# A change to a kernel

A Trainium2 kernel in Tile. Each change is traced through the code before it is run; then its result is given, and at the end why.

## The inputs

The reference program's inputs, by name, type and shape:

~~~text
x: float32 [8, 512, 256]
itok_B_0_7: int32 [8]
condB_tauraws: float32 [8]
cond_256: float32 [8, 64]
condB_bn2: float32 [8]
cond_1024: float32 [8, 256]
L0_cond_weight: float32 [8, 256, 256]
L0_cond_bias: float32 [8, 256]
L0_attn_Wq: float32 [256, 256]
L0_attn_Wk: float32 [256, 256]
L0_attn_Wv: float32 [256, 256]
L0_attn_Wo: float32 [256, 256]
L0_attn_G1: float32 [256, 16]
L0_attn_G2: float32 [16, 256]
L0_attn_gamma: float32 [256]
L0_attn_beta: float32 [256]
L0_attn_theta: float32 [16, 1, 16]
L0_cond2_tau_ctx: float32 []
L0_cond2_Wg: float32 [256, 512]
L0_cond2_bg: float32 [256]
L0_cond2_Wn1: float32 [64, 256]
L0_cond2_bn1: float32 [64]
L0_cond2_Wsoma: float32 [256, 256]
L0_cond2_bsoma: float32 [256]
L0_cond2_Wtemp: float32 [256, 256]
L0_cond2_btemp: float32 [256]
L0_cond2_Wout: float32 [256, 256]
L0_cond2_gamma: float32 [256]
L0_cond2_beta: float32 [256]
L0_ffn_w_gate: float32 [1024, 256]
L0_ffn_w_up: float32 [1024, 256]
L0_ffn_w_down: float32 [256, 1024]
~~~

## The kernel

This version passes the check below.

~~~python
from contextlib import ExitStack
import concourse.bass as bass
import concourse.tile as tile
from concourse import mybir
from concourse.masks import make_identity
from concourse._compat import with_exitstack
F32 = mybir.dt.float32
BF = mybir.dt.bfloat16
I32 = mybir.dt.int32
AF = mybir.ActivationFunctionType
ALU = mybir.AluOpType
AX = mybir.AxisListType
P = 128
EPS = 1e-5
MAGIC = 12582912.0
TWO_PI_1 = 6.28125
TWO_PI_2 = 0.001934051513671875
TWO_PI_3 = 1.2556659146e-06
INV_TWO_PI = 0.15915494309189535
HALF_PI = 1.5707963267948966
PI_BELOW = 3.1415925
@with_exitstack
def adaln_attn_ffn_kernel(ctx: ExitStack, tc: tile.TileContext, a: dict, out: bass.AP):
    nc = tc.nc
    x = a["x"]
    B, T, C = x.shape
    NT = T // P
    KC = C // P
    NS = a["weightT"].shape[0]
    H, HD = 16, 16
    NG = 4
    D = a["blend"].shape[0]
    HN = a["wn1T"].shape[1]
    INNER = a["w_gateT"].shape[1]
    KI = INNER // P
    cp = ctx.enter_context(tc.tile_pool(name="const", bufs=1))
    ps = ctx.enter_context(tc.tile_pool(name="ps", bufs=5, space=bass.MemoryType.PSUM))
    ps_e = ctx.enter_context(tc.tile_pool(name="ps_e", bufs=1, space=bass.MemoryType.PSUM))
    ps_o = ctx.enter_context(tc.tile_pool(name="ps_o", bufs=1, space=bass.MemoryType.PSUM))
    p1 = ctx.enter_context(tc.tile_pool(name="p1", bufs=1))
    p2 = ctx.enter_context(tc.tile_pool(name="p2", bufs=2))
    p3 = ctx.enter_context(tc.tile_pool(name="p3", bufs=3))
    def bank(name, dtype=F32):
        return ps.tile([P, 512 if dtype == F32 else 1024], dtype, tag="ps", name=name)
    ident = cp.tile([P, P], F32, name="ident")
    make_identity(nc, ident)
    ident_bf = cp.tile([P, P], BF, name="ident_bf")
    nc.vector.tensor_copy(ident_bf, ident)
    ones = cp.tile([P, P], F32, name="ones")
    nc.vector.memset(ones, 1.0)
    eps_col = cp.tile([P, 1], F32, name="eps_col")
    nc.vector.memset(eps_col, EPS)
    tri = cp.tile([P, P], F32, name="tri")
    nc.gpsimd.affine_select(
        out=tri, in_=ones, pattern=[[1, P]], compare_op=ALU.is_ge, fill=0.0, base=0, channel_multiplier=-1
    )
    bdmask = cp.tile([P, 4 * HD], F32, name="bdmask")
    nc.vector.memset(bdmask, 0.0)
    for j in range(4):
        nc.vector.memset(bdmask[32 * j : 32 * (j + 1), j * HD : (j + 1) * HD], 1.0)
    sid_t = cp.tile([1, B], I32, name="sid_t")
    nc.sync.dma_start(sid_t, a["sid"].rearrange("(o n) -> o n", o=1))
    def load_input(b):
        xs = p2.tile([P, NT, C], F32, tag="x", name=f"x_{b}")
        nc.sync.dma_start(xs, x[b].rearrange("(t p) c -> p t c", p=P))
        sid = nc.sync.value_load(sid_t[0:1, b : b + 1], min_val=0, max_val=NS - 1)
        wt = p2.tile([P, KC, C], F32, tag="wt", name=f"wt_{b}")
        nc.sync.dma_start(
            wt,
            a["weightT"].rearrange("s (k p) o -> s p k o", p=P)[bass.ds(sid, 1)].rearrange("s p k o -> (s p) k o"),
        )
        bt = p2.tile([P, KC], F32, tag="bt", name=f"bt_{b}")
        nc.sync.dma_start(bt, a["biasT"][bass.ds(sid, 1)].rearrange("s p k -> (s p) k"))
        return xs, wt, bt
    first_input = load_input(0)
    def load_w(name, src, pool=cp, tag=None, eng=nc.scalar):
        rows, cols = src.shape
        t = pool.tile([P, rows // P, cols], F32, tag=tag or name, name=name)
        eng.dma_start(t, src.rearrange("(k p) n -> p k n", p=P))
        return t
    def load_row(name, src):
        t = cp.tile([P, src.shape[0]], F32, name=name)
        nc.scalar.dma_start(t, src.partition_broadcast(P))
        return t
    theta_c = cp.tile([P, NG], F32, name="theta_c")
    nc.scalar.dma_start(theta_c, a["theta_c"])
    wdup = {}
    for n in ("wq", "wk"):
        raw = load_w(n + "_raw", a[n], p2, "gate")
        t = cp.tile([P, KC, H, 2, HD], F32, name=n + "_d")
        for e in range(2):
            nc.gpsimd.tensor_copy(t[:, :, :, e, :], raw.rearrange("p k (h d) -> p k h d", d=HD))
        wdup[n] = t.rearrange("p k h e d -> p k (h e d)")
    wv = load_w("wv", a["wv"])
    wo = load_w("wo", a["wo"])
    g1 = load_w("g1", a["g1"])
    g2 = cp.tile([HD, C], F32, name="g2")
    nc.scalar.dma_start(g2, a["g2"])
    gamma_a = load_row("gamma_a", a["gamma_a"])
    beta_a = load_row("beta_a", a["beta_a"])
    cs = cp.tile([P, NG, T], F32, name="cs")
    pos = p1.tile([P, T], F32, tag="h1", name="pos")
    nc.gpsimd.iota(pos, pattern=[[1, T]], base=0, channel_multiplier=0, allow_small_or_imprecise_dtypes=True)
    row_i = p1.tile([P, 1], I32, tag="row_i", name="row_i")
    nc.gpsimd.iota(row_i, pattern=[[0, 1]], base=0, channel_multiplier=1)
    nc.vector.tensor_scalar(row_i, row_i, 16, None, ALU.bitwise_and)
    is_cos = p1.tile([P, 1], F32, tag="is_cos", name="is_cos")
    nc.vector.tensor_scalar(is_cos, row_i, -1.0 / 16.0, 1.0, ALU.mult, ALU.add)
    quarter = p1.tile([P, 1], F32, tag="quarter", name="quarter")
    nc.vector.tensor_scalar(quarter, is_cos, 0.25, None, ALU.mult)
    half_pi = p1.tile([P, 1], F32, tag="half_pi", name="half_pi")
    nc.vector.tensor_scalar(half_pi, is_cos, HALF_PI, None, ALU.mult)
    for g in range(NG):
        ang = p2.tile([P, T], F32, tag="kT", name=f"ang_{g}")
        nc.vector.tensor_scalar(ang, pos, theta_c[:, g : g + 1], None, ALU.mult)
        turns = p2.tile([P, T], F32, tag="qT", name=f"turns_{g}")
        nc.vector.tensor_scalar(turns, ang, INV_TWO_PI, quarter, ALU.mult, ALU.add)
        nc.vector.tensor_scalar(turns, turns, MAGIC, -MAGIC, ALU.add, ALU.add)
        for part in (TWO_PI_1, TWO_PI_2, TWO_PI_3):
            nc.vector.scalar_tensor_tensor(ang, turns, -part, ang, ALU.mult, ALU.add)
        nc.vector.tensor_scalar(ang, ang, half_pi, PI_BELOW, ALU.add, ALU.min)
        nc.vector.tensor_scalar(ang, ang, -PI_BELOW, None, ALU.max)
        nc.scalar.activation(cs[:, g, :], ang, AF.Sin)
    vz_bufs = []
    for i in range(2):
        vz = cp.tile([P, NT, H // 2, 4, HD], F32, name=f"vz{i}")
        nc.gpsimd.memset(vz, 0.0)
        vz_bufs.append(vz)
    def chunk(t):
        return slice(t * P, (t + 1) * P)
    def layer_stats(src, mv_row):
        st = p3.tile([P, nc.vector.BN_STATS_DIM], F32, tag="bn", name="bn")
        nc.vector.bn_stats(st, src)
        nc.vector.bn_aggr(mv_row, st)
    def layer_rstd(mv, name):
        r = p2.tile([P, NT], F32, tag="rstd", name=name)
        nc.scalar.activation(r, mv[:, :, 1], AF.Sqrt, bias=eps_col)
        nc.vector.reciprocal(r, r)
        return r
    def attention(b, xs, wt, bt, done):
        xT = p1.tile([P, KC, T], F32, tag="xog", name=f"xT_{b}")
        for k in range(KC):
            pt = bank(f"pxT_{b}_{k}")
            for t in range(NT):
                nc.tensor.transpose(pt[:, chunk(t)], xs[:, t, chunk(k)], ident)
            nc.scalar.copy(xT[:, k, :], pt)
        yT = p1.tile([P, KC, T], F32, tag="yT", name=f"yT_{b}")
        for o in range(KC):
            py = bank(f"py_{b}_{o}")
            for k in range(KC):
                nc.tensor.matmul(py, wt[:, k, chunk(o)], xT[:, k, :], start=k == 0, stop=k == KC - 1)
            nc.scalar.activation(yT[:, o, :], py, AF.Identity, bias=bt[:, o : o + 1])
        nc.gpsimd.tensor_add(xs, xs, beta_a.unsqueeze(1).to_broadcast([P, NT, C]))
        vz = vz_bufs[b % 2]
        for t in range(0, NT, 2):
            pv = bank(f"pv_{b}_{t}").rearrange("p (t c) -> p t c", t=2)
            for u in range(2):
                for k in range(KC):
                    nc.tensor.matmul(
                        pv[:, u, :], yT[:, k, chunk(t + u)], wv[:, k, :], start=k == 0, stop=k == KC - 1
                    )
            for u in range(2):
                nc.scalar.copy(vz[:, t + u, :, 0:4:3, :], pv[:, u, :].rearrange("p (a e d) -> p a e d", e=2, d=HD))
        yield
        aT = p1.tile([P, KC, T], F32, tag="aT", name=f"aT_{b}")
        for g in range(NG):
            qk = []
            for n in ("wk", "wq"):
                pq = bank(f"p{n}_{b}_{g}")
                for k in range(KC):
                    nc.tensor.matmul(pq, wdup[n][:, k, chunk(g)], yT[:, k, :], start=k == 0, stop=k == KC - 1)
                sg = p2.tile([P, T], F32, tag="sg", name=f"sg{n}_{b}_{g}")
                nc.scalar.activation(sg, pq, AF.Sigmoid)
                nc.vector.tensor_mul(sg, pq, sg)
                dst = p2.tile([P, T], F32, tag=n[1] + "T", name=f"{n[1]}T_{b}_{g}")
                nc.gpsimd.tensor_mul(dst, sg, cs[:, g, :])
                qk.append(dst)
            kT, qT = qk
            pk = bank(f"pk_{b}_{g}")[:, : (NT - 1) * P]
            for c in range(NT - 1):
                nc.tensor.transpose(pk[:, chunk(c)], kT[:, chunk(c)], ident)
            kt = p2.tile([P, (NT - 1) * P], F32, tag="kt", name=f"kt_{b}_{g}")
            nc.scalar.copy(kt, pk)
            pst = bank(f"pst_{b}_{g}")[:, : (NT - 1) * 64].rearrange("p (c f) -> p c f", f=64)
            for c in range(NT - 1):
                nc.tensor.matmul(
                    pst[:, c, :], kt[:, chunk(c)], vz[:, c, 2 * g : 2 * g + 2, 0:4:3, :], start=True, stop=True
                )
            st = p2.tile([P, NT - 1, 64], F32, tag="st", name=f"st_{b}_{g}")
            nc.vector.tensor_mul(st, pst, bdmask.unsqueeze(1).to_broadcast([P, NT - 1, 64]))
            for c in range(1, NT - 1):
                nc.gpsimd.tensor_add(st[:, c, :], st[:, c, :], st[:, c - 1, :])
            if g % 2 == 0:
                po = ps_o.tile([P, T], F32, tag="po", name=f"po_{b}_{g}")
            for hh in range(2):
                pe = ps_e.tile([P, 2, T], F32, tag="pe", name=f"pe_{b}_{g}_{hh}")
                for c in range(NT):
                    for e in range(2):
                        r = slice(32 * (2 * hh + e), 32 * (2 * hh + e) + 32)
                        nc.tensor.matmul(pe[:, e, chunk(c)], kT[r, chunk(c)], qT[r, chunk(c)], start=True, stop=True)
                et = p2.tile([P, 2 * NT, P], F32, tag="et", name=f"et_{b}_{g}_{hh}")
                nc.vector.tensor_mul(
                    et,
                    pe.rearrange("p e (c n) -> p (e c) n", n=P),
                    tri.unsqueeze(1).to_broadcast([P, 2 * NT, P]),
                )
                q0 = 32 * (2 * (g % 2) + hh)
                for c in range(NT):
                    dst = po[q0 : q0 + 32, chunk(c)]
                    if c:
                        nc.tensor.matmul(
                            dst, st[:, c - 1, 32 * hh : 32 * hh + 32], qT[:, chunk(c)], start=True, stop=False
                        )
                    for e in range(2):
                        nc.tensor.matmul(
                            dst,
                            vz[:, c, 2 * g + hh, 2 * e : 2 * e + 2, :].rearrange("p e d -> p (e d)"),
                            et[:, e * NT + c, :],
                            start=c == 0 and e == 0,
                            stop=e == 1,
                        )
            if g % 2 == 1:
                nc.scalar.copy(aT[:, g // 2, :], po)
            yield
        pg = bank(f"pg_{b}")
        for k in range(KC):
            nc.tensor.matmul(pg[:HD, :], g1[:, k, :], yT[:, k, :], start=k == 0, stop=k == KC - 1)
        g1T = p1.tile([HD, T], F32, tag="g1T", name=f"g1T_{b}")
        nc.scalar.copy(g1T, pg[:HD, :])
        og = p1.tile([P, NT, C], F32, tag="xog", name=f"og_{b}")
        mv = p2.tile([P, NT, 2], F32, tag="mv", name=f"mv_{b}")
        for t in range(0, NT, 2):
            pgt = bank(f"pgt_{b}_{t}").rearrange("p (t c) -> p t c", t=2)
            for u in range(2):
                nc.tensor.matmul(pgt[:, u, :], g1T[:, chunk(t + u)], g2, start=True, stop=True)
            gate = p2.tile([P, 2, C], F32, tag="gate", name=f"gate_{b}_{t}")
            nc.scalar.activation(gate, pgt, AF.Sigmoid)
            pw = bank(f"pw_{b}_{t}").rearrange("p (t c) -> p t c", t=2)
            for u in range(2):
                for k in range(KC):
                    nc.tensor.matmul(
                        pw[:, u, :], aT[:, k, chunk(t + u)], wo[:, k, :], start=k == 0, stop=k == KC - 1
                    )
            nc.vector.tensor_mul(og[:, t : t + 2, :], pw, gate)
            for u in range(2):
                layer_stats(og[:, t + u, :], mv[:, t + u, :])
            yield
        rstd = layer_rstd(mv, f"rstd_a{b}")
        x2 = p2.tile([P, NT, C], F32, tag="x2", name=f"x2_{b}")
        for t in range(NT):
            nc.vector.scalar_tensor_tensor(
                og[:, t, :], og[:, t, :], mv[:, t, 0:1], gamma_a, ALU.subtract, ALU.mult
            )
            nc.vector.scalar_tensor_tensor(
                x2[:, t, :], og[:, t, :], rstd[:, t : t + 1], xs[:, t, :], ALU.mult, ALU.add
            )
        done.append(x2)
    w = {}
    def setup_cond2():
        for n in ("wgT", "wn1T", "wsomaT", "wtempT", "woutT"):
            w[n] = load_w(n, a[n], eng=nc.gpsimd)
        for n in ("bg", "gamma_c", "beta_c"):
            w[n] = load_row(n, a[n])
        w["wn2"] = cp.tile([HN + 1, D], F32, name="wn2")
        nc.gpsimd.dma_start(w["wn2"][:HN, :], a["wn2T"])
        nc.gpsimd.dma_start(w["wn2"][HN : HN + 1, :], a["bn2"].rearrange("(o d) -> o d", o=1))
        w["bn1"] = cp.tile([HN, 1], F32, name="bn1")
        nc.gpsimd.dma_start(w["bn1"], a["bn1"].rearrange("(p o) -> p o", o=1))
        for n in ("bsoma", "btemp"):
            w[n] = cp.tile([P, KC], F32, name=n)
            nc.gpsimd.dma_start(w[n], a[n])
        def softplus(tau, shape, name):
            e = p1.tile(shape, F32, tag=name + "_e", name=name + "_e")
            nc.vector.scalar_tensor_tensor(e, tau, -1.0, tau, ALU.mult, ALU.max)
            nc.scalar.activation(e, e, AF.Exp, scale=-1.0)
            nc.scalar.activation(e, e, AF.Ln, bias=1.0)
            sp = cp.tile(shape, F32, name=name)
            nc.vector.scalar_tensor_tensor(sp, tau, 0.0, e, ALU.max, ALU.add)
            return sp
        tau = p1.tile([P, D + 1], F32, tag="tau", name="tau")
        nc.gpsimd.dma_start(tau, a["taus"].partition_broadcast(P))
        tau_d = p1.tile([D, 1], F32, tag="tau_d", name="tau_d")
        nc.gpsimd.dma_start(tau_d, a["taus"][:D].rearrange("(p o) -> p o", o=1))
        sp = softplus(tau, [P, D + 1], "sp")
        nsp = cp.tile([P, D + 1], F32, name="nsp")
        nc.vector.tensor_scalar(nsp, sp, -1.0, None, ALU.mult)
        sp_d = softplus(tau_d, [D, 1], "sp_d")
        nsp_d = cp.tile([D, 1], F32, name="nsp_d")
        nc.vector.tensor_scalar(nsp_d, sp_d, -1.0, None, ALU.mult)
        w["alpha"] = cp.tile([P, 1], F32, name="alpha")
        nc.scalar.activation(w["alpha"], nsp[:, D : D + 1], AF.Exp)
        lag = p1.tile([P, P], F32, tag="lag", name="lag")
        nc.gpsimd.iota(lag, pattern=[[1, P]], base=0, channel_multiplier=-1, allow_small_or_imprecise_dtypes=True)
        nc.vector.tensor_scalar(lag, lag, 0.0, None, ALU.max)
        w["decay"] = cp.tile([P, D, P], F32, name="decay")
        for d in range(D):
            nc.scalar.activation(w["decay"][:, d, :], lag, AF.Exp, scale=nsp[:, d : d + 1])
        nc.gpsimd.tensor_mul(w["decay"], w["decay"], tri.unsqueeze(1).to_broadcast([P, D, P]))
        left = p1.tile([P, 1], F32, tag="left", name="left")
        nc.gpsimd.iota(left, pattern=[[0, 1]], base=P - 1, channel_multiplier=-1, allow_small_or_imprecise_dtypes=True)
        w["tail"] = cp.tile([P, D], F32, name="tail")
        nc.vector.tensor_scalar(w["tail"], nsp[:, :D], left, None, ALU.mult)
        nc.scalar.activation(w["tail"], w["tail"], AF.Exp)
        ahead = p1.tile([D, P], F32, tag="ahead", name="ahead")
        nc.gpsimd.iota(ahead, pattern=[[1, P]], base=1, channel_multiplier=0, allow_small_or_imprecise_dtypes=True)
        w["head"] = cp.tile([D, P], F32, name="head")
        nc.scalar.activation(w["head"], ahead, AF.Exp, scale=nsp_d)
        w["over"] = cp.tile([D, 1], F32, name="over")
        nc.scalar.activation(w["over"], nsp_d, AF.Exp, scale=float(P))
        bw = cp.tile([P, D, C], F32, name="bw")
        nc.gpsimd.dma_start(
            bw.rearrange("p d c -> p (d c)"), a["blend"].rearrange("d c -> (d c)").partition_broadcast(P)
        )
        red = p1.tile([P, C], F32, tag="red", name="red")
        nc.vector.tensor_reduce(red, bw.rearrange("p d c -> p c d"), AX.X, ALU.max)
        nc.vector.tensor_sub(bw, bw, red.unsqueeze(1).to_broadcast([P, D, C]))
        nc.scalar.activation(bw, bw, AF.Exp)
        nc.vector.tensor_reduce(red, bw.rearrange("p d c -> p c d"), AX.X, ALU.add)
        nc.vector.reciprocal(red, red)
        nc.vector.tensor_mul(bw, bw, red.unsqueeze(1).to_broadcast([P, D, C]))
        w["bw"] = bw
        w["bw_d"] = cp.tile([D, C], F32, name="bw_d")
        for d in range(D):
            nc.sync.dma_start(w["bw_d"][d : d + 1, :], bw[0:1, d, :])
    def cond2(b, x2):
        xT = p1.tile([P, KC, T], F32, tag="x2T", name=f"x2T_{b}")
        cT = p1.tile([P, KC, T], F32, tag="cT", name=f"cT_{b}")
        for k in range(KC):
            pt = bank(f"px2T_{b}_{k}")
            for t in range(NT):
                nc.tensor.transpose(pt[:, chunk(t)], x2[:, t, chunk(k)], ident)
            nc.scalar.copy(xT[:, k, :], pt)
            nc.vector.tensor_tensor_scan(
                cT[:, k, :], w["alpha"].to_broadcast([P, T]), xT[:, k, :], 0.0, ALU.mult, ALU.add
            )
        ph = bank(f"ph_{b}")
        for k in range(KC):
            nc.tensor.matmul(ph[:HN, :], w["wn1T"][:, k, :], xT[:, k, :], start=k == 0, stop=k == KC - 1)
        h1 = p1.tile([HN + 1, T], F32, tag="h1", name=f"h1_{b}")
        nc.gpsimd.memset(h1[HN : HN + 1, :], 1.0)
        nc.scalar.activation(h1[:HN, :], ph[:HN, :], AF.Gelu, bias=w["bn1"])
        soma = p1.tile([P, KC, T], F32, tag="soma", name=f"soma_{b}")
        for o in range(KC):
            pso = bank(f"pso_{b}_{o}")
            for k in range(KC):
                nc.tensor.matmul(pso, w["wsomaT"][:, k, chunk(o)], xT[:, k, :], start=k == 0, stop=k == KC - 1)
            nc.scalar.activation(soma[:, o, :], pso, AF.Gelu, bias=w["bsoma"][:, o : o + 1])
        pm = bank(f"pm_{b}")[:, : NT * D].rearrange("p (t d) -> p t d", t=NT)
        for t in range(NT):
            nc.tensor.matmul(pm[:, t, :], h1[:, chunk(t)], w["wn2"], start=True, stop=True)
        mod = p2.tile([P, NT, D], F32, tag="mod", name=f"mod_{b}")
        nc.scalar.activation(mod, pm, AF.Sigmoid)
        nc.vector.tensor_scalar(mod, mod, 0.5, None, ALU.add)
        modt = p2.tile([P, NT, D], F32, tag="modt", name=f"modt_{b}")
        nc.gpsimd.tensor_mul(modt, mod, w["tail"].unsqueeze(1).to_broadcast([P, NT, D]))
        gated = p1.tile([P, NT, C], F32, tag="gated", name=f"gated_{b}")
        for t in range(0, NT, 2):
            pwg = bank(f"pwg_{b}_{t}").rearrange("p (t c) -> p t c", t=2)
            for u in range(2):
                for k in range(2 * KC):
                    src = xT if k < KC else cT
                    nc.tensor.matmul(
                        pwg[:, u, :],
                        src[:, k % KC, chunk(t + u)],
                        w["wgT"][:, k, :],
                        start=k == 0,
                        stop=k == 2 * KC - 1,
                    )
            gt = gated[:, t : t + 2, :]
            nc.vector.tensor_add(gt, pwg, w["bg"].unsqueeze(1).to_broadcast([P, 2, C]))
            nc.scalar.activation(gt, gt, AF.Sigmoid)
            nc.vector.tensor_mul(gt, gt, x2[:, t : t + 2, :])
        carry = p1.tile([D, NT, C], F32, tag="carry", name=f"carry_{b}")
        nc.gpsimd.memset(carry[:, 0, :], 0.0)
        for t in range(NT - 1):
            pc = bank(f"pc_{b}_{t}")[:D, :C]
            nc.tensor.matmul(pc, modt[:, t, :], gated[:, t, :], start=True, stop=True)
            if t == 0:
                nc.vector.tensor_mul(carry[:, 1, :], pc, w["bw_d"])
            else:
                fresh = p2.tile([D, C], F32, tag="fresh", name=f"fresh_{b}_{t}")
                nc.vector.tensor_mul(fresh, pc, w["bw_d"])
                nc.vector.scalar_tensor_tensor(
                    carry[:, t + 1, :], carry[:, t, :], w["over"], fresh, ALU.mult, ALU.add
                )
        tempT = p1.tile([P, KC, T], F32, tag="cT", name=f"tempT_{b}")
        for t in range(0, NT, 2):
            ptr = bank(f"ptr_{b}_{t}")
            for d in range(D):
                gd = p2.tile([P, 2, C], F32, tag="gd", name=f"gd_{b}_{t}_{d}")
                for u in range(2):
                    nc.vector.scalar_tensor_tensor(
                        gd[:, u, :],
                        gated[:, t + u, :],
                        mod[:, t + u, d : d + 1],
                        w["bw"][:, d, :],
                        ALU.mult,
                        ALU.mult,
                    )
                nc.tensor.matmul(
                    ptr, w["decay"][:, d, :], gd.rearrange("p t c -> p (t c)"), start=d == 0, stop=False
                )
            nc.tensor.matmul(
                ptr, w["head"], carry[:, t : t + 2, :].rearrange("p t c -> p (t c)"), start=False, stop=True
            )
            temp = p2.tile([P, 2, C], F32, tag="gate", name=f"temp_{b}_{t}")
            nc.scalar.copy(temp.rearrange("p t c -> p (t c)"), ptr)
            ptt = bank(f"ptt_{b}_{t}").rearrange("p (k n) -> p k n", k=KC)
            for k in range(KC):
                for u in range(2):
                    nc.tensor.transpose(ptt[:, k, chunk(u)], temp[:, u, chunk(k)], ident)
            nc.scalar.copy(tempT[:, :, t * P : (t + 2) * P], ptt)
        for o in range(KC):
            pgt = bank(f"ptg_{b}_{o}")
            for k in range(KC):
                nc.tensor.matmul(pgt, w["wtempT"][:, k, chunk(o)], tempT[:, k, :], start=k == 0, stop=k == KC - 1)
            gate = p2.tile([P, T], F32, tag="gate", name=f"tgate_{b}_{o}")
            nc.scalar.activation(gate, pgt, AF.Sigmoid, bias=w["btemp"][:, o : o + 1])
            nc.gpsimd.tensor_mul(soma[:, o, :], soma[:, o, :], gate)
        c2 = p1.tile([P, NT, C], F32, tag="c2", name=f"c2_{b}")
        mv = p2.tile([P, NT, 2], F32, tag="mvc", name=f"mvc_{b}")
        for t in range(0, NT, 2):
            pw = bank(f"pwo_{b}_{t}").rearrange("p (t c) -> p t c", t=2)
            for u in range(2):
                for k in range(KC):
                    nc.tensor.matmul(
                        pw[:, u, :], soma[:, k, chunk(t + u)], w["woutT"][:, k, :], start=k == 0, stop=k == KC - 1
                    )
            nc.scalar.copy(c2[:, t : t + 2, :], pw)
            for u in range(2):
                layer_stats(c2[:, t + u, :], mv[:, t + u, :])
        rstd = layer_rstd(mv, f"rstd_c{b}")
        for t in range(NT):
            nc.vector.scalar_tensor_tensor(
                c2[:, t, :], c2[:, t, :], mv[:, t, 0:1], w["gamma_c"], ALU.subtract, ALU.mult
            )
            nc.vector.scalar_tensor_tensor(
                c2[:, t, :], c2[:, t, :], rstd[:, t : t + 1], w["beta_c"], ALU.mult, ALU.add
            )
        return c2
    def setup_ffn():
        w["wstep"] = cp.tile([P, 3], F32, name="wstep")
        for i, n in enumerate(("w_gateT", "w_upT", "w_downT")):
            rows, cols = a[n].shape
            half = rows // P // 2
            src = a[n].rearrange("(s k p) n -> s p k n", p=P, s=2)
            raws = []
            sums = p2.tile([P, 2], F32, tag="sums", name=f"sums_{i}")
            for s in range(2):
                raw = p2.tile([P, half * cols], F32, tag="h", name=f"{n}_raw_{s}")
                nc.gpsimd.dma_start(raw.rearrange("p (k n) -> p k n", k=half), src[s])
                nc.vector.tensor_reduce(sums[:, s : s + 1], raw, AX.X, ALU.add, apply_absolute_value=True)
                raws.append(raw)
            pt = bank(f"pwsum_{i}")
            for s in range(2):
                nc.tensor.matmul(pt[:, :1], ones, sums[:, s : s + 1], start=s == 0, stop=s == 1)
            mean = p2.tile([P, 1], F32, tag="wmean", name=f"wmean_{i}")
            nc.vector.tensor_scalar(mean, pt[:, :1], 1.0 / (rows * cols), 1e-5, ALU.mult, ALU.max)
            nc.vector.tensor_scalar(w["wstep"][:, i : i + 1], mean, 1.0 / 127.0, None, ALU.mult)
            inv = p2.tile([P, 1], F32, tag="winv", name=f"winv_{i}")
            nc.vector.reciprocal(inv, mean)
            q = cp.tile([P, rows // P, cols], BF, name=n)
            for s, raw in enumerate(raws):
                nc.vector.tensor_scalar(raw, raw, inv, 1.0, ALU.mult, ALU.min)
                nc.vector.tensor_scalar(raw, raw, -1.0, MAGIC, ALU.max, ALU.add)
                nc.vector.tensor_scalar(
                    q[:, s * half : (s + 1) * half, :].rearrange("p k n -> p (k n)"), raw, -MAGIC, None, ALU.add
                )
            w[n] = q
    def act_scales(amax, shape, name):
        nc.vector.tensor_scalar(amax, amax, 1e-5, None, ALU.max)
        inv = p2.tile(shape, F32, tag="inv" + name[0], name=name)
        nc.vector.reciprocal(inv, amax)
        nc.vector.tensor_scalar(inv, inv, 127.0, None, ALU.mult)
        return inv
    def ffn(b, c2, x2):
        amax = p2.tile([P, NT], F32, tag="amax", name=f"amax_{b}")
        nc.vector.tensor_reduce(amax, c2, AX.X, ALU.max, apply_absolute_value=True)
        inv = act_scales(amax, [P, NT], f"c_inv_{b}")
        steps = p2.tile([P, 2, NT], F32, tag="steps", name=f"steps_{b}")
        for i in range(2):
            nc.vector.tensor_scalar(steps[:, i, :], amax, w["wstep"][:, i : i + 1], None, ALU.mult)
        cq = p1.tile([P, NT, C], BF, tag="cq", name=f"cq_{b}")
        for t in range(NT):
            nc.vector.tensor_scalar(c2[:, t, :], c2[:, t, :], inv[:, t : t + 1], MAGIC, ALU.mult, ALU.add)
        nc.vector.tensor_scalar(cq, c2, -MAGIC, None, ALU.add)
        pt = bank(f"pcq_{b}", BF).rearrange("p (k n) -> p k n", k=KC)
        for k in range(KC):
            for t in range(NT):
                nc.tensor.transpose(pt[:, k, chunk(t)], cq[:, t, chunk(k)], ident_bf)
        cqT = p2.tile([P, KC, T], BF, tag="cqT", name=f"cqT_{b}")
        nc.scalar.copy(cqT, pt)
        yield
        for t in range(NT):
            h = p2.tile([P, INNER], F32, tag="h", name=f"h_{b}_{t}")
            for j in range(INNER // 512):
                cols = slice(j * 512, (j + 1) * 512)
                pgu = []
                for n in ("w_gateT", "w_upT"):
                    pm = bank(f"p{n}_{b}_{t}_{j}")
                    for k in range(KC):
                        nc.tensor.matmul(pm, cqT[:, k, chunk(t)], w[n][:, k, cols], start=k == 0, stop=k == KC - 1)
                    pgu.append(pm)
                sig = p2.tile([P, 512], F32, tag="sig", name=f"sig_{b}_{t}_{j}")
                nc.scalar.activation(sig, pgu[0], AF.Sigmoid, scale=steps[:, 0, t : t + 1])
                nc.vector.scalar_tensor_tensor(sig, pgu[0], steps[:, 0, t : t + 1], sig, ALU.mult, ALU.mult)
                nc.vector.scalar_tensor_tensor(h[:, cols], pgu[1], steps[:, 1, t : t + 1], sig, ALU.mult, ALU.mult)
            yield
            hmax = p2.tile([P, 1], F32, tag="hmax", name=f"hmax_{b}_{t}")
            nc.vector.tensor_reduce(hmax, h, AX.X, ALU.max, apply_absolute_value=True)
            hinv = act_scales(hmax, [P, 1], f"h_inv_{b}_{t}")
            hstep = p2.tile([P, 1], F32, tag="hstep", name=f"hstep_{b}_{t}")
            nc.vector.tensor_scalar(hstep, hmax, w["wstep"][:, 2:3], None, ALU.mult)
            nc.vector.tensor_scalar(h, h, hinv, MAGIC, ALU.mult, ALU.add)
            hq = p2.tile([P, INNER], BF, tag="hq", name=f"hq_{b}_{t}")
            nc.vector.tensor_scalar(hq, h, -MAGIC, None, ALU.add)
            pt = bank(f"phq_{b}_{t}", BF)
            for k in range(KI):
                nc.tensor.transpose(pt[:, chunk(k)], hq[:, chunk(k)], ident_bf)
            hqT = p2.tile([P, INNER], BF, tag="hqT", name=f"hqT_{b}_{t}")
            nc.scalar.copy(hqT, pt)
            pd = bank(f"pd_{b}_{t}")[:, :C]
            for k in range(KI):
                nc.tensor.matmul(pd, hqT[:, chunk(k)], w["w_downT"][:, k, :], start=k == 0, stop=k == KI - 1)
            res = p2.tile([P, C], F32, tag="res", name=f"res_{b}_{t}")
            nc.vector.scalar_tensor_tensor(res, pd, hstep, x2[:, t, :], ALU.mult, ALU.add)
            nc.sync.dma_start(out[b, chunk(t), :], res)
            yield
    def in_turns(*stages):
        stages = list(stages)
        while stages:
            for g in list(stages):
                if next(g, stages) is stages:
                    stages.remove(g)
    done = []
    in_turns(attention(0, *first_input, done))
    setup_cond2()
    for b in range(B):
        x2 = done.pop()
        nxt = load_input(b + 1) if b + 1 < B else None
        c2 = cond2(b, x2)
        if b == 0:
            setup_ffn()
        if nxt:
            in_turns(ffn(b, c2, x2), attention(b + 1, *nxt, done))
        else:
            in_turns(ffn(b, c2, x2))
def kernel(**inputs):
    import numpy as np
    import concourse.bacc as bacc
    from concourse.bass_utils import run_bass_kernel_spmd
    i = {k: np.asarray(v) for k, v in inputs.items()}
    L = "L0_"
    blocks = lambda v: v.reshape(*v.shape[:-1], -1, P).swapaxes(-1, -2)
    theta = i[L + "attn_theta"].reshape(4, 4, 1, 16)
    theta = np.broadcast_to(theta, (4, 4, 2, 16)).reshape(4, P).T
    laid = {
        "x": i["x"],
        "sid": i["itok_B_0_7"],
        "weightT": i[L + "cond_weight"].transpose(0, 2, 1),
        "biasT": blocks(i[L + "cond_bias"]),
        "wq": i[L + "attn_Wq"],
        "wk": i[L + "attn_Wk"],
        "wv": i[L + "attn_Wv"],
        "wo": i[L + "attn_Wo"],
        "g1": i[L + "attn_G1"],
        "g2": i[L + "attn_G2"],
        "gamma_a": i[L + "attn_gamma"],
        "beta_a": i[L + "attn_beta"],
        "theta_c": theta,
        "taus": np.concatenate([i["condB_tauraws"], i[L + "cond2_tau_ctx"].reshape(1)]),
        "wgT": i[L + "cond2_Wg"].T,
        "bg": i[L + "cond2_bg"],
        "wn1T": i[L + "cond2_Wn1"].T,
        "bn1": i[L + "cond2_bn1"],
        "wn2T": i["cond_256"].T,
        "bn2": i["condB_bn2"],
        "blend": i["cond_1024"],
        "wsomaT": i[L + "cond2_Wsoma"].T,
        "bsoma": blocks(i[L + "cond2_bsoma"]),
        "wtempT": i[L + "cond2_Wtemp"].T,
        "btemp": blocks(i[L + "cond2_btemp"]),
        "woutT": i[L + "cond2_Wout"].T,
        "gamma_c": i[L + "cond2_gamma"],
        "beta_c": i[L + "cond2_beta"],
        "w_gateT": i[L + "ffn_w_gate"].T,
        "w_upT": i[L + "ffn_w_up"].T,
        "w_downT": i[L + "ffn_w_down"].T,
    }
    nc = bacc.Bacc("TRN2", target_bir_lowering=False, num_devices=1)
    arrays, aps = {}, {}
    for name, v in laid.items():
        v = np.ascontiguousarray(v)
        arrays[f"in_{name}_dram"] = v
        aps[name] = nc.dram_tensor(f"in_{name}_dram", v.shape, mybir.dt.from_np(v.dtype), kind="ExternalInput").ap()
    shape = i["x"].shape
    out = nc.dram_tensor("out_0_dram", shape, F32, kind="ExternalOutput").ap()
    with tile.TileContext(nc) as tc:
        adaln_attn_ffn_kernel(tc, aps, out)
    r = run_bass_kernel_spmd(nc, [arrays], core_ids=[0])
    return r.results[0]["out_0_dram"]
~~~

## The check

Each version is built for the chip and then run in the instruction-level simulator with its race detector on. The run must end, and the outputs must be finite and agree with the reference within bounds. A version can fail by a data race, a semaphore race, a deadlock, NaN or inf, wrong values, a read of memory that it has not written, or a refusal by the build. The simulator fills memory that was never written with NaN and refuses most reads of bytes that still belong to an earlier tile. Tile gives a tile its slot at its first write; tiles of one tag take their slots in the order in which the code first writes them, while other ready work may be reordered; a deadlock over slots is found when the kernel is built.

## Change 1, to the kernel above

~~~diff
--- before.py
+++ after.py
@@ -40,6 +40,7 @@
     p1 = ctx.enter_context(tc.tile_pool(name="p1", bufs=1))
     p2 = ctx.enter_context(tc.tile_pool(name="p2", bufs=2))
     p3 = ctx.enter_context(tc.tile_pool(name="p3", bufs=3))
+    p4 = ctx.enter_context(tc.tile_pool(name="p4", bufs=4))
     def bank(name, dtype=F32):
         return ps.tile([P, 512 if dtype == F32 else 1024], dtype, tag="ps", name=name)
     ident = cp.tile([P, P], F32, name="ident")
@@ -111,9 +112,9 @@
     half_pi = p1.tile([P, 1], F32, tag="half_pi", name="half_pi")
     nc.vector.tensor_scalar(half_pi, is_cos, HALF_PI, None, ALU.mult)
     for g in range(NG):
-        ang = p2.tile([P, T], F32, tag="kT", name=f"ang_{g}")
+        ang = p4.tile([P, T], F32, tag="kT", name=f"ang_{g}")
         nc.vector.tensor_scalar(ang, pos, theta_c[:, g : g + 1], None, ALU.mult)
-        turns = p2.tile([P, T], F32, tag="qT", name=f"turns_{g}")
+        turns = p4.tile([P, T], F32, tag="qT", name=f"turns_{g}")
         nc.vector.tensor_scalar(turns, ang, INV_TWO_PI, quarter, ALU.mult, ALU.add)
         nc.vector.tensor_scalar(turns, turns, MAGIC, -MAGIC, ALU.add, ALU.add)
         for part in (TWO_PI_1, TWO_PI_2, TWO_PI_3):
@@ -121,11 +122,8 @@
         nc.vector.tensor_scalar(ang, ang, half_pi, PI_BELOW, ALU.add, ALU.min)
         nc.vector.tensor_scalar(ang, ang, -PI_BELOW, None, ALU.max)
         nc.scalar.activation(cs[:, g, :], ang, AF.Sin)
-    vz_bufs = []
-    for i in range(2):
-        vz = cp.tile([P, NT, H // 2, 4, HD], F32, name=f"vz{i}")
-        nc.gpsimd.memset(vz, 0.0)
-        vz_bufs.append(vz)
+    vz = cp.tile([P, NT, H // 2, 4, HD], F32, name="vz")
+    nc.gpsimd.memset(vz, 0.0)
     def chunk(t):
         return slice(t * P, (t + 1) * P)
     def layer_stats(src, mv_row):
@@ -151,7 +149,6 @@
                 nc.tensor.matmul(py, wt[:, k, chunk(o)], xT[:, k, :], start=k == 0, stop=k == KC - 1)
             nc.scalar.activation(yT[:, o, :], py, AF.Identity, bias=bt[:, o : o + 1])
         nc.gpsimd.tensor_add(xs, xs, beta_a.unsqueeze(1).to_broadcast([P, NT, C]))
-        vz = vz_bufs[b % 2]
         for t in range(0, NT, 2):
             pv = bank(f"pv_{b}_{t}").rearrange("p (t c) -> p t c", t=2)
             for u in range(2):
@@ -163,65 +160,84 @@
                 nc.scalar.copy(vz[:, t + u, :, 0:4:3, :], pv[:, u, :].rearrange("p (a e d) -> p a e d", e=2, d=HD))
         yield
         aT = p1.tile([P, KC, T], F32, tag="aT", name=f"aT_{b}")
-        for g in range(NG):
-            qk = []
-            for n in ("wk", "wq"):
-                pq = bank(f"p{n}_{b}_{g}")
-                for k in range(KC):
-                    nc.tensor.matmul(pq, wdup[n][:, k, chunk(g)], yT[:, k, :], start=k == 0, stop=k == KC - 1)
-                sg = p2.tile([P, T], F32, tag="sg", name=f"sg{n}_{b}_{g}")
-                nc.scalar.activation(sg, pq, AF.Sigmoid)
-                nc.vector.tensor_mul(sg, pq, sg)
-                dst = p2.tile([P, T], F32, tag=n[1] + "T", name=f"{n[1]}T_{b}_{g}")
-                nc.gpsimd.tensor_mul(dst, sg, cs[:, g, :])
-                qk.append(dst)
-            kT, qT = qk
-            pk = bank(f"pk_{b}_{g}")[:, : (NT - 1) * P]
-            for c in range(NT - 1):
-                nc.tensor.transpose(pk[:, chunk(c)], kT[:, chunk(c)], ident)
-            kt = p2.tile([P, (NT - 1) * P], F32, tag="kt", name=f"kt_{b}_{g}")
-            nc.scalar.copy(kt, pk)
-            pst = bank(f"pst_{b}_{g}")[:, : (NT - 1) * 64].rearrange("p (c f) -> p c f", f=64)
-            for c in range(NT - 1):
-                nc.tensor.matmul(
-                    pst[:, c, :], kt[:, chunk(c)], vz[:, c, 2 * g : 2 * g + 2, 0:4:3, :], start=True, stop=True
-                )
-            st = p2.tile([P, NT - 1, 64], F32, tag="st", name=f"st_{b}_{g}")
-            nc.vector.tensor_mul(st, pst, bdmask.unsqueeze(1).to_broadcast([P, NT - 1, 64]))
-            for c in range(1, NT - 1):
-                nc.gpsimd.tensor_add(st[:, c, :], st[:, c, :], st[:, c - 1, :])
-            if g % 2 == 0:
-                po = ps_o.tile([P, T], F32, tag="po", name=f"po_{b}_{g}")
-            for hh in range(2):
-                pe = ps_e.tile([P, 2, T], F32, tag="pe", name=f"pe_{b}_{g}_{hh}")
-                for c in range(NT):
-                    for e in range(2):
-                        r = slice(32 * (2 * hh + e), 32 * (2 * hh + e) + 32)
-                        nc.tensor.matmul(pe[:, e, chunk(c)], kT[r, chunk(c)], qT[r, chunk(c)], start=True, stop=True)
-                et = p2.tile([P, 2 * NT, P], F32, tag="et", name=f"et_{b}_{g}_{hh}")
-                nc.vector.tensor_mul(
-                    et,
-                    pe.rearrange("p e (c n) -> p (e c) n", n=P),
-                    tri.unsqueeze(1).to_broadcast([P, 2 * NT, P]),
-                )
-                q0 = 32 * (2 * (g % 2) + hh)
-                for c in range(NT):
-                    dst = po[q0 : q0 + 32, chunk(c)]
-                    if c:
-                        nc.tensor.matmul(
-                            dst, st[:, c - 1, 32 * hh : 32 * hh + 32], qT[:, chunk(c)], start=True, stop=False
-                        )
-                    for e in range(2):
-                        nc.tensor.matmul(
-                            dst,
-                            vz[:, c, 2 * g + hh, 2 * e : 2 * e + 2, :].rearrange("p e d -> p (e d)"),
-                            et[:, e * NT + c, :],
-                            start=c == 0 and e == 0,
-                            stop=e == 1,
-                        )
-            if g % 2 == 1:
-                nc.scalar.copy(aT[:, g // 2, :], po)
-            yield
+        for half in range(NG // 2):
+            kTs, qTs, sts = [], [], []
+            for g in (2 * half, 2 * half + 1):
+                qk = []
+                for n in ("wk", "wq"):
+                    pq = bank(f"p{n}_{b}_{g}")
+                    for k in range(KC):
+                        nc.tensor.matmul(pq, wdup[n][:, k, chunk(g)], yT[:, k, :], start=k == 0, stop=k == KC - 1)
+                    sg = p2.tile([P, T], F32, tag="sg", name=f"sg{n}_{b}_{g}")
+                    nc.scalar.activation(sg, pq, AF.Sigmoid)
+                    nc.vector.tensor_mul(sg, pq, sg)
+                    dst = p4.tile([P, T], F32, tag=n[1] + "T", name=f"{n[1]}T_{b}_{g}")
+                    nc.gpsimd.tensor_mul(dst, sg, cs[:, g, :])
+                    qk.append(dst)
+                kT, qT = qk
+                kTs.append(kT)
+                qTs.append(qT)
+                pk = bank(f"pk_{b}_{g}")[:, : (NT - 1) * P]
+                for c in range(NT - 1):
+                    nc.tensor.transpose(pk[:, chunk(c)], kT[:, chunk(c)], ident)
+                kt = p2.tile([P, (NT - 1) * P], F32, tag="kt", name=f"kt_{b}_{g}")
+                nc.scalar.copy(kt, pk)
+                pst = bank(f"pst_{b}_{g}")[:, : (NT - 1) * 64].rearrange("p (c f) -> p c f", f=64)
+                for c in range(NT - 1):
+                    nc.tensor.matmul(
+                        pst[:, c, :], kt[:, chunk(c)], vz[:, c, 2 * g : 2 * g + 2, 0:4:3, :], start=True, stop=True
+                    )
+                st = p2.tile([P, NT - 1, 64], F32, tag="st", name=f"st_{b}_{g}")
+                nc.vector.tensor_mul(st, pst, bdmask.unsqueeze(1).to_broadcast([P, NT - 1, 64]))
+                for c in range(1, NT - 1):
+                    nc.gpsimd.tensor_add(st[:, c, :], st[:, c, :], st[:, c - 1, :])
+                sts.append(st)
+                yield
+            po = ps_o.tile([P, T], F32, tag="po", name=f"po_{b}_{half}")
+            for c0 in range(0, NT, 2):
+                for hh in range(2):
+                    pe = ps_e.tile([P, 2, 2, 2, P], F32, tag="pe", name=f"pe_{b}_{half}_{c0}_{hh}")
+                    for c in (c0, c0 + 1):
+                        for i in range(2):
+                            for e in range(2):
+                                r = slice(32 * (2 * hh + e), 32 * (2 * hh + e) + 32)
+                                nc.tensor.matmul(
+                                    pe[:, e, i, c - c0, :],
+                                    kTs[i][r, chunk(c)],
+                                    qTs[i][r, chunk(c)],
+                                    start=True,
+                                    stop=True,
+                                )
+                    et = p2.tile([P, 2, 2, 2, P], F32, tag="et", name=f"et_{b}_{half}_{c0}_{hh}")
+                    nc.vector.tensor_mul(
+                        et.rearrange("p e i c n -> p (e i c) n"),
+                        pe.rearrange("p e i c n -> p (e i c) n"),
+                        tri.unsqueeze(1).to_broadcast([P, 8, P]),
+                    )
+                    for c in (c0, c0 + 1):
+                        dst = [po[32 * (2 * i + hh) : 32 * (2 * i + hh) + 32, chunk(c)] for i in range(2)]
+                        if c:
+                            for i in range(2):
+                                nc.tensor.matmul(
+                                    dst[i],
+                                    sts[i][:, c - 1, 32 * hh : 32 * hh + 32],
+                                    qTs[i][:, chunk(c)],
+                                    start=True,
+                                    stop=False,
+                                )
+                        for e in range(2):
+                            for i in range(2):
+                                nc.tensor.matmul(
+                                    dst[i],
+                                    vz[:, c, 2 * (2 * half + i) + hh, 2 * e : 2 * e + 2, :].rearrange(
+                                        "p e d -> p (e d)"
+                                    ),
+                                    et[:, e, i, c - c0, :],
+                                    start=c == 0 and e == 0,
+                                    stop=e == 1,
+                                )
+                yield
+            nc.scalar.copy(aT[:, half, :], po)
         pg = bank(f"pg_{b}")
         for k in range(KC):
             nc.tensor.matmul(pg[:HD, :], g1[:, k, :], yT[:, k, :], start=k == 0, stop=k == KC - 1)
~~~

### Trace

1. The hunks, in order.
- Hunk 1 adds the SBUF pool `p4` with `bufs=4`.
- Hunk 2 moves `ang` (tag "kT") and `turns` (tag "qT") from `p2` to `p4`.
- Hunk 3 replaces `vz0` and `vz1` with one `vz` in `cp`, zeroed once.
- Hunk 4 drops `vz = vz_bufs[b % 2]`; `attention` uses the outer `vz`.
- Hunk 5 pairs the groups: `kT`, `qT` go to `p4`, two `st` stay live, `po` is made after both groups, `pe` and `et` become `[P, 2, 2, 2, P]`, the matmul loops and yields are reordered.

2. Shapes. `py = bank(...)` takes 512 columns from `xT[:, k, :]`, so T = 512 and NT = 4. `pv` splits 512 columns in two, so C = 256 and KC = 2.

3. SBUF space, per partition. Does the pool move overflow?
- "kT" and "qT" tiles are 512 × 4 = 2048 bytes. Before: 2 tags × 2 slots × 2 KiB = 8 KiB. After: 2 × 4 × 2 KiB = 16 KiB, so +8 KiB.
- `vz` is 4 × 8 × 4 × 16 × 4 = 8192 bytes; one copy instead of two gives −8 KiB.
- `et` was 8 × 128 × 4 = 4096 bytes and is 2 × 2 × 2 × 128 × 4 = 4096 bytes.
- Every use of tags "kT" and "qT" has left `p2`: `ang`, `turns` and `dst`. The net change is zero.

4. PSUM space. `ps` holds 5 banks, `pe` is 1024 fp32 = 4096 bytes = 2 banks as before, `po` is 1 bank. The total stays 8 of 8.

5. The single `vz`. Who writes the bytes before they are read?
- `nc.gpsimd.memset(vz, 0.0)` covers all of it. `nc.scalar.copy(vz[:, t + u, :, 0:4:3, :], ...)` rewrites slots 0 and 3 for t + u = 0..3 in each batch; slots 1 and 2 stay zero.
- With the local assignment gone, `vz` resolves to the enclosing function's tile, defined before `attention` is called.
- Can batch 1 overwrite values that batch 0 still reads? `in_turns(attention(0, ...))` runs to its end, and each later `in_turns` holds one `attention`. All reads of batch b are traced before the copies of batch b + 1, so Tile sees a write after read on one tile and places the wait. The batches serialise on `vz` with no cycle.

6. Slots in `p4` and `p2`. Can a first write wait on a reader traced after it?
- "kT": `ang_0..3` take four slots and are released by their Sin activations. Half 0 writes `kT_0`, `kT_1`; half 1 writes `kT_2`, `kT_3`. Two must be live together, four exist. "qT" is the same.
- "st" has 2 slots. `st_0` and `st_1` are both live until the `po` matmuls of half 0, at c = 3 reading `sts[i][:, 2, ...]`. `st_2` waits on those; they need `et`, `pe`, `qTs`, `vz`, all traced earlier than `st_2`.
- While `st_2` waits, `pst_2` holds one "ps" bank, but the `pe`/`po` work uses `ps_e` and `ps_o` only, so it finishes and frees the slot.
- `po` of half 1 waits on `nc.scalar.copy(aT[:, half, :], po)` of half 0, which is traced before it.
- `ffn` shares only tag "ps" with this part, and every bank is written and read between two yields. No hold-and-wait crosses a yield.

7. Layout of `pe`. The offset of `pe[:, e, i, c - c0, :]` is e × 512 + i × 256 + (c − c0) × 128 elements, so e picks the bank. For hh = 0, rows 0–31 write bank 0 and rows 32–63 write bank 1; for hh = 1, rows 64–95 and 96–127. The Trainium skill, PSUM — Partial Sum Buffer, warns that different row tiles writing one bank × quadrant collide. Within one `pe` tile each bank receives a single row tile, for both i and both c. Between hh = 0 and hh = 1 the row tile changes, but the new `pe` takes the one slot only after the `tensor_mul` into `et` has read the old one, and that read waits for the old matmuls. All eight 128-column pieces are written with `start=True, stop=True`; clearing bits leaves finished data intact.

8. The `et` multiply. One PSUM input of 8 × 128 columns plus `tri` broadcast to `[P, 8, P]` from SBUF, all starting at partition 0. The merge `(e i c)` is contiguous in both tiles, and `et[:, e, i, c - c0, :]` reads the piece written for the same e, i, c.

9. Accumulation in `po`, one bank. The quadrant is 2i + hh. The same PSUM page states that a starting matmul clears the bits of the bank only on the quadrants it writes, and that groups in different quadrants are independent. Run for hh = 0:
- c = 0: e = 0 gives i = 0 (quadrant 0, start) and i = 1 (quadrant 2, start); e = 1 adds to each and stops.
- c = 1: `sts[0][:, 0, 0:32]` starts quadrant 0, `sts[1][:, 0, 0:32]` starts quadrant 2; the start flag `c == 0 and e == 0` is false afterwards, so four matmuls add.
- hh = 1 does the same on quadrants 1 and 3.
- c0 = 2: c = 2 and c = 3 start with `sts[i][:, 1]` and `sts[i][:, 2]`, inside the NT − 1 = 3 entries.
Two groups are open at once in the bank, but on quadrants hh and 2 + hh. Within a quadrant each group stops before the next column chunk starts; the Trainium skill, TensorE: Matmul & The Clock Gate, states that matmuls start and end in program order. All these matmuls contract over 128 partitions, so they are column tiles of one row tile. The 4 × 4 blocks of `po` are all written before the copy.

10. Index mapping. Old: rows 32(2(g % 2) + hh), pair 2g + hh, output `aT[:, g // 2, :]`. New, with g = 2·half + i: rows 32(2i + hh), pair 2(2·half + i) + hh, output `aT[:, half, :]`. For half = 1, i = 1, hh = 1: rows 96–127, pair 7, `aT[:, 1, :]`, equal to old g = 3. The order of terms per element (state, e = 0, e = 1) is kept, so the sums match.

11. Yields. Each half now yields four times, against two before. Each generator is driven until exhausted, and `done.append(x2)` precedes the next `done.pop()`. Only the interleaving with `ffn` shifts.

12. Weighing. Space is unchanged, the slot counts cover the longer lifetimes, and the indices reproduce the old mapping. The riskiest new access is the interleaved pair of open groups in the `po` bank; the line `dst = [po[32 * (2 * i + hh) : 32 * (2 * i + hh) + 32, chunk(c)] ...]` puts them in separate quadrants. How the builder treats two open groups in one bank is not printed, and the forecast does not rest on it. The version is expected to pass.

Verdict before the run: it passes the check (chance of passing: 85 in 100).

### Result

The version passed the check. It also gave the right result on a Trainium2 chip.

## Why change 1 passed

A near version failed with a data race:

~~~text
PsumBankConflict: PSUM bank conflict (core 0): PE WRITE(pe_0_0_0_296) and the earlier PE WRITE(pe_0_0_0_296) both use PSUM bank 5, partitions 0-31, and nothing orders them: the earlier instruction is PE instruction #28 and engine PE is only synchronized with PE instructions through #24. PSUM collision: two Tensor Engine matmuls from different row tiles (stationary operands at SBUF partitions 0 and 64, tiling mode 32x128) write the same PSUM bank quadrant (partitions 0-127 and 0-127) without ordering. The PE array runs different row tiles of one tiling mode concurrently; on trn2 this is NRT error 1004 (PSUM_COLLISION) at 4 or more fp32 columns per matmul and silently wrong sums at 1-2 columns [cut]
~~~

From that version to this one:

~~~diff
--- before.py
+++ after.py
@@ -195,36 +195,47 @@
                 yield
             po = ps_o.tile([P, T], F32, tag="po", name=f"po_{b}_{half}")
-            for c in range(NT):
-                pe = ps_e.tile([P, 2, 4, P], F32, tag="pe", name=f"pe_{b}_{half}_{c}")
-                for q in range(4):
-                    for e in range(2):
-                        r = slice(32 * (2 * (q % 2) + e), 32 * (2 * (q % 2) + e) + 32)
-                        nc.tensor.matmul(
-                            pe[:, e, q, :], kTs[q // 2][r, chunk(c)], qTs[q // 2][r, chunk(c)], start=True, stop=True
-                        )
-                et = p2.tile([P, 8, P], F32, tag="et", name=f"et_{b}_{half}_{c}")
-                nc.vector.tensor_mul(
-                    et, pe.rearrange("p e q n -> p (e q) n"), tri.unsqueeze(1).to_broadcast([P, 8, P])
-                )
-                if c:
-                    for q in range(4):
-                        nc.tensor.matmul(
-                            po[32 * q : 32 * q + 32, chunk(c)],
-                            sts[q // 2][:, c - 1, 32 * (q % 2) : 32 * (q % 2) + 32],
-                            qTs[q // 2][:, chunk(c)],
-                            start=True,
-                            stop=False,
-                        )
-                for e in range(2):
-                    for q in range(4):
-                        nc.tensor.matmul(
-                            po[32 * q : 32 * q + 32, chunk(c)],
-                            vz[:, c, 4 * half + q, 2 * e : 2 * e + 2, :].rearrange("p e d -> p (e d)"),
-                            et[:, 4 * e + q, :],
-                            start=c == 0 and e == 0,
-                            stop=e == 1,
-                        )
-                if c % 2:
-                    yield
+            for c0 in range(0, NT, 2):
+                for hh in range(2):
+                    pe = ps_e.tile([P, 2, 2, 2, P], F32, tag="pe", name=f"pe_{b}_{half}_{c0}_{hh}")
+                    for c in (c0, c0 + 1):
+                        for i in range(2):
+                            for e in range(2):
+                                r = slice(32 * (2 * hh + e), 32 * (2 * hh + e) + 32)
+                                nc.tensor.matmul(
+                                    pe[:, e, i, c - c0, :],
+                                    kTs[i][r, chunk(c)],
+                                    qTs[i][r, chunk(c)],
+                                    start=True,
+                                    stop=True,
+                                )
+                    et = p2.tile([P, 2, 2, 2, P], F32, tag="et", name=f"et_{b}_{half}_{c0}_{hh}")
+                    nc.vector.tensor_mul(
+                        et.rearrange("p e i c n -> p (e i c) n"),
+                        pe.rearrange("p e i c n -> p (e i c) n"),
+                        tri.unsqueeze(1).to_broadcast([P, 8, P]),
+                    )
+                    for c in (c0, c0 + 1):
+                        dst = [po[32 * (2 * i + hh) : 32 * (2 * i + hh) + 32, chunk(c)] for i in range(2)]
+                        if c:
+                            for i in range(2):
+                                nc.tensor.matmul(
+                                    dst[i],
+                                    sts[i][:, c - 1, 32 * hh : 32 * hh + 32],
+                                    qTs[i][:, chunk(c)],
+                                    start=True,
+                                    stop=False,
+                                )
+                        for e in range(2):
+                            for i in range(2):
+                                nc.tensor.matmul(
+                                    dst[i],
+                                    vz[:, c, 2 * (2 * half + i) + hh, 2 * e : 2 * e + 2, :].rearrange(
+                                        "p e d -> p (e d)"
+                                    ),
+                                    et[:, e, i, c - c0, :],
+                                    start=c == 0 and e == 0,
+                                    stop=e == 1,
+                                )
+                yield
             nc.scalar.copy(aT[:, half, :], po)
         pg = bank(f"pg_{b}")
~~~

The weak place is the score tile `pe`. Each score matmul contracts over 32 partitions, `r = slice(32 * (2 * hh + e), ...)`, so each `r` is a different row tile. The Trainium skill, PSUM — Partial Sum Buffer, states that different row tiles must not write one bank × quadrant at once; the message gives the same rule.

Here `pe = ps_e.tile([P, 2, 2, 2, P], ...)` is made inside `for hh in range(2)`. Index `e` steps 512 fp32, one bank, so with `hh` fixed each bank gets one row tile across both `i` and both `c`. When `hh` changes, the new `pe` needs the single `ps_e` slot, so it waits for the `tensor_mul` into `et`, which waited for the earlier matmuls. The original kernel had the same per-`hh` tile.

The near version put all four `q` into one `pe` of shape `[P, 2, 4, P]`, with rows starting at `32 * (2 * (q % 2) + e)`. Bank `e = 0` then takes partitions 0 and 64 with no wait between, matching "SBUF partitions 0 and 64"; the pair is likely `q = 0` and `q = 1`. At 128 columns per matmul the message predicts error 1004 on a chip (not run).

The trace in hindsight. Step 7 decided it: one row tile per bank of `pe`, with the slot handover ordering the change of `hh`. One step is false and one is too wide. Step 5 says "each later `in_turns` holds one `attention`"; the last, `in_turns(ffn(b, c2, x2))`, holds none, which leaves the ordering on `vz` intact. Step 6 says "every bank is written and read between two yields". That holds for the "ps" and `pe` banks only: `po` is written across the yields of the `c0` loop and read after the last one, which does no harm because `ffn` never uses `ps_o`. The sums of steps 3, 4, 7 and 10 recount correctly. Step 12 ranked the open groups in `po` as riskiest, while the near failure lies in `pe`. Its doubt about the builder and two open groups in one bank is settled: the build accepted them, and the chip run gave right values.

To carry over. When 32-row matmuls are regrouped into a shared PSUM tile, list for each bank the start partitions of the stationary operands that write it. Two different starts of one tiling mode on one bank × quadrant need a wait, such as a new tile that takes the slot after a read, or an explicit drain between them.
